# A change to a kernel

A Trainium2 kernel in raw Bass. Each change is traced through the code before it is run; then its result is given, and at the end why.

## The inputs

From the reference program:

~~~python
kernel_name = 'mk_xattn_ffn_d1_seqx_r8_f7d8eb'
~~~

The reference program's inputs, by name, type and shape:

~~~text
x: float32 [32, 56, 128]
ctx_1024: float32 [32, 1500, 128]
mask_BxSxS2_bf1: bool [32, 56, 1500]
L0_xattn_Wk: float32 [128, 128]
L0_xattn_bk: float32 [128]
L0_xattn_Wq: float32 [128, 128]
L0_xattn_bq: float32 [128]
L0_xattn_Wv: float32 [128, 128]
L0_xattn_bv: float32 [128]
L0_xattn_Wo: float32 [128, 128]
L0_xattn_bo: float32 [128]
L0_ffn_gate_w: float32 [128, 8]
L0_ffn_gate_b: float32 [8]
L0_ffn_w1: float32 [8, 128, 512]
L0_ffn_b1: float32 [8, 512]
L0_ffn_w2: float32 [8, 512, 128]
L0_ffn_b2: float32 [8, 128]
~~~

## The kernel

This version passes the check below. Parts that the changes do not touch are left out, as marked.

~~~python
from contextlib import ExitStack
import numpy as np
import concourse.bass as bass
from concourse import mybir
B, S, S2, D = 32, 56, 1500, 128
H, HD = 16, 8
E, FF, TOP_K = 8, 512, 2
CAP = int(1.25 * B * S / E)
FULL, REST, STACK = 2, 32, 4
SLOTS = 128 * FULL + REST
STACKS, RESTS = E // STACK, E // STACK + 1
HIDS = STACK + 1
PAD = 64
PAIRS = B // 2
GP = 2
GROUPS = PAIRS // GP
GT = GP * 2 * PAD
UNITS = 2 * PAIRS
KEYS = S + 1
HP = H // 2
SLAB, SLABS = 32, 4
SH = SLAB // HD
VW = 2 * (HD + 1)
# ... lines 24 to 36 stand in the diff
CHUNKS = [(n, 4) for n in range(0, PAIRS, 4)]
KQ = 4
KCH = 25
N_KCH = S2 // KQ // KCH
WARM_START, WARM_SCATTER, WARM_LANDING = 11, 14, 9
WARM_DRAIN = {16: (4, 5), 17: (6, 5), 18: (4,), 19: (4,), 20: (4,)}
CB_BEFORE, CB_VALID, CB_CAUSAL, CB_BASE, CB_ONE = 128, 256, 384, 384 + S, 384 + S + GP * E
CB = CB_ONE + 128
WQK_LAST, WQK_HEAD, WQK_EXPERT, WQK_TOKEN = 2 * D + 3, 2 * D + 3 + E, 2 * D + 3 + E + SH, 2 * D + 3 + 2 * E + SH
# ... lines 46 to 49 left out
WVO = WVO_BO + D
WG_GATE, WG_CENTRE, WG_BO = D, D + E, 2 * D + E
WG = WG_BO + 1
SCALE = float(1.0 / np.sqrt(np.float32(HD)))
# ... lines 54 to 74 stand in the diff
    if value <= 0:
        return
    eng.wait_ge(sem, value)
def hold(eng, passed):
    eng.sem_inc(passed, 1)
def build(nc, x, x_t, ctx_t, ctx, mask, wqk, wvo, wg, consts_b, w1, b1, w2, b2, out):
    f32, bf16, i32, u8 = mybir.dt.float32, mybir.dt.bfloat16, mybir.dt.int32, mybir.dt.uint8
    ALU, ACT, X = mybir.AluOpType, mybir.ActivationFunctionType, mybir.AxisListType.X
    add, sub, mult = ALU.add, ALU.subtract, ALU.mult
    with ExitStack() as stack:
        def sb(name, shape, dt=f32):
            return stack.enter_context(nc.sbuf_tensor(name, shape, dt))
        def sem(name):
            return stack.enter_context(nc.semaphore(name))
        def dram(name, shape, dt=f32):
            return nc.dram_tensor(name, shape, dt, kind="Internal").ap()
        slots_d = dram("slots_d", (E * SLOTS, REC))
        choice_d = dram("choice_d", (N_DST, D))
        sums_d = dram("sums_d", (KQ * B, D))
        ident = sb("ident", [128, 128])
        warm = sb("warm", [128, 512], bf16)
        cb = sb("cb", [128, CB], bf16)
        ident_b, before, valid = cb[:, 0:128], cb[:, CB_BEFORE:CB_BEFORE + 128], cb[:, CB_VALID:CB_VALID + 128]
        causal, base_row, one_row_b = cb[:, CB_CAUSAL:CB_CAUSAL + S], cb[0:1, CB_BASE:CB_BASE + GP * E], cb[0:1, CB_ONE:CB]
        wqk_s = sb("wqk_s", [128, WQK])
        bk_s, bv_s = wqk_s[:, 2 * D + 1:2 * D + 2], wqk_s[:, 2 * D + 2:2 * D + 3]
        last_slot, head_of = wqk_s[:, WQK_LAST:WQK_LAST + E], wqk_s[:, WQK_HEAD:WQK_HEAD + SH]
        expert_no, token = wqk_s[:, WQK_EXPERT:WQK_EXPERT + E], wqk_s[:, WQK_TOKEN:WQK_TOKEN + PAIRS]
# ... lines 103 to 109 stand in the diff
        wg_s = sb("wg_s", [128, WG])
        gate_c = sb("gate_c", [128, SLAB])
        gate_bo = sb("gate_bo", [128, 1])
        xT = sb("xT", [128, PAIRS * 128])
        gate_xT = sb("gate_xT", [128, 512])
        b1_s = sb("b1_s", [128, E, FC])
        b2_s = sb("b2_s", [128, E, D])
        xs = sb("xs", [128, PAIRS, D])
        x2 = sb("x2", [128, PAIRS, REC])
# ... lines 119 to 124 stand in the diff
        all_gone = sb("all_gone", [1, 1], i32)
        key_sum = sb("key_sum", [128, D])
# ... lines 127 to 133 stand in the diff
        head_keys = [sb(f"head_keys{i}", [128, SH, GT]) for i in range(2)]
        vals = [sb(f"vals{i}", [128, 2 * GP, HP, VW]) for i in range(2)]
        row_max = sb("row_max", [128, GP, H])
        probs = [sb(f"probs{p}", [128, H, PAD]) for p in range(GP)]
# ... lines 138 to 140 left out
        yT = sb("yT", [128, GT])
# ... lines 142 to 149 left out
        earlier = sb("earlier", [128, PAIRS, E], bf16)
# ... lines 151 to 153 left out
        slot_i = sb("slot_i", [128, TOP_K, PAIRS], i32)
# ... lines 155 to 157 left out
        xr = sb("xr", [128, RESTS, REC])
# ... lines 159 to 164 left out
        b2_rest = sb("b2_rest", [128, RESTS, D])
# ... lines 166 to 168 left out
        zeros, empty = sb("zeros", [128, ZC]), sb("empty", [128, ZR, REC])
        chosen = sb("chosen", [128, TOP_K, PAIRS, D])
        keys_c = chosen[:].rearrange("p k n d -> p (k n) d")[:, 0:KCH, :]
        score_p = stack.enter_context(nc.psum_tensor("score_p", [128, SLABS, 512], f32))
        bank = [score_p[:, i, :] for i in range(SLABS)]
        bank += [stack.enter_context(nc.psum_tensor(f"bank{i}", [128, 512], f32)) for i in range(SLABS, 8)]
        named = {b: t[:, :] for b, t in zip("ABCD", bank[4:8])}
        score_v = score_p[:, :, 0:SH * KEYS].rearrange("q i (h k) -> q i h k", k=KEYS)
        x_in = [sem(f"x_in{i}") for i in range(3)]
# ... lines 178 to 197 stand in the diff
        stat2_d, mv2_d, ve2_d, rs2_d = (sem(n) for n in ("stat2_d", "mv2_d", "ve2_d", "rs2_d"))
        logits_d, top_d, top_i_d, onehot_d, ratio_d, weigh_step, weigh_d, taken_d, earlier_d, place, slot_d, token_d, lower_d = (
            sem(n) for n in ("logits_d", "top_d", "top_i_d", "onehot_d", "ratio_d", "weigh_step", "weigh_d", "taken_d", "earlier_d",
                             "place", "slot_d", "token_d", "lower_d"))
        disp_out = sem("disp_out")
        w1_in, w2_in = sem("w1_in"), sem("w2_in")
        xg_in = [sem(f"xg_in{e}") for e in range(E)]
        xgn_d, xrn_d = sem("xgn_d"), sem("xrn_d")
        xgT_d, xgT_ev, up_d, hid_a, hid_v = (sem(n) for n in ("xgT_d", "xgT_ev", "up_d", "hid_a", "hid_v"))
# ... lines 207 to 210 left out
        rest_clear, comb_rest, comb_last = sem("rest_clear"), sem("comb_rest"), sem("comb_last")
# ... lines 212 to 218 left out
        def at(kind, t):
            return named[PLACE[kind, t][0]]
        def wait_filled(eng, kind, t):
            b, i = PLACE[kind, t]
            eng.wait_ge(filled[b], i + 1)
        def wait_emptied(eng, kind, t):
            b, i = PLACE[kind, t]
            eng.wait_ge(emptied[b], i + 1)
        def emptied_by(kind, t):
            return emptied[PLACE[kind, t][0]]
        def tile_in(sems, t):
            return sems[min(t, 2)]
# ... lines 231 to 290 left out
        def _(pool):
            gp = nc.gpsimd
            gp.memset(ident[:], 0.0).then_inc(const_step, 1)
            gp.memset(minus_half[:], -0.5).then_inc(const_step, 1)
            pool.wait_ge(const_step, 2)
            gp.affine_select(out=ident[:], in_=ident[:], compare_op=ALU.not_equal, fill=1.0, base=0,
                             pattern=[[-1, 128]], channel_multiplier=1).then_inc(ident_done, 1)
            gp.memset(minus_one[:], -1.0).then_inc(const_step, 1)
            gp.memset(mean[:], 0.0).then_inc(const_step, 1)
            gp.memset(earlier[:, 0, :], 0.0).then_inc(earlier_d, 1)
            for i in range(2):
# ... lines 302 to 316 stand in the diff
                with pool.If(flag > 0):
                    gp.memset(key_sum[:], 0.0).then_inc(slow_step, 1)
                    quarters = ctx.rearrange("b (w c k) d -> (b w) c k d", w=KQ, k=KCH)
                    with pool.Fori(0, N_KCH) as c:
                        pool.wait_ge(slow_step, c * KCH + 1)
                        pool.dma_start(keys_c, quarters[:, c]).then_inc(slow_dma, 16)
                        pool.wait_ge(slow_dma, c * 16 + 16)
                        hold(pool, passed["pool"])
# ... lines 325 to 343 left out
            def weigh(r):
                first, size = ROUTED[r]
                tiles = slice(first, first + size)
                pool.wait_ge(onehot_d, r + 1)
                pool.wait_ge(ratio_d, first + size)
                gp.tensor_scalar(den[:, tiles], ratio[:, tiles], 1.0, None, add).then_inc(weigh_step, 1)
                pool.wait_ge(weigh_step, 4 * r + 1)
                gp.tensor_tensor(weight[:, 0, tiles], den[:, tiles], minus_one[:, 0:size], ALU.pow).then_inc(weigh_step, 1)
                pool.wait_ge(weigh_step, 4 * r + 2)
                gp.tensor_tensor(weight[:, 1, tiles], weight[:, 0, tiles], ratio[:, tiles], mult).then_inc(weigh_step, 1)
                pool.wait_ge(weigh_step, 4 * r + 3)
                gp.tensor_tensor(shares[:, :, tiles], onehot[:, :, tiles],
                                 weight[:, :, tiles].unsqueeze(3).broadcast_to([128, TOP_K, size, E]), mult).then_inc(weigh_step, 1)
                pool.wait_ge(weigh_step, 4 * r + 4)
                gp.tensor_tensor(x2[:, tiles, WEIGHT:WEIGHT + E], shares[:, 0, tiles], shares[:, 1, tiles], add).then_inc(weigh_d, 1)
            def count(r):
                if r == len(ROUTED) - 1:
                    return
                first, size = ROUTED[r]
                pool.wait_ge(taken_d, r + 1)
# ... lines 364 to 416 stand in the diff
                                      in_offset=None, bounds_check=N_DST - 1, oob_is_err=False).then_inc(sem, 16)
            def send(e, i):
                if e == 0:
                    pool.wait_ge(choices_cleared, 16 * TOP_K)
# ... lines 421 to 424 left out
            def send_rest(k, rows, done, sem):
# ... lines 426 to 436 left out
        def _(act):
            sc = nc.scalar
            act.dma_start(wqk_s[:], wqk).then_inc(wqk_in, 16)
            act.dma_start(m8[:], mask).then_inc(mask_in, 16)
            act.dma_start(cb[:], consts_b).then_inc(consts_in, 16)
            act.dma_start(wvo_s[:], wvo).then_inc(wvo_in, 16)
            act.dma_start(wg_s[:], wg).then_inc(wg_in, 16)
            act.wait_ge(one_done, 1)
            sc.activation(rows_kept[:], one_row[0:1, 0:1], ACT.Exp).then_inc(table_in, 1)
            def empty_queries(t):
                wait_filled(act, "q", t)
# ... lines 448 to 461 stand in the diff
            def empty_v(t):
                if t == 0:
                    act.wait_ge(vals_clear, 3)
                wait_filled(act, "v", t)
                if t >= 2:
                    wait_filled(act, "mix", GP * (t - 1) - 1)
                projected = at("v", t)[:, 0:GT].rearrange("k (p h two d) -> k p h two d", p=GP, two=2, d=HD)
                for j in range(2):
                    for to in range(2):
                        last = sc.activation(vals[t % 2][PAD * to:PAD * (to + 1), j:2 * GP:2, :,
                                                         (HD + 1) * to:(HD + 1) * to + HD],
                                             projected[PAD * j:PAD * (j + 1), :, :, to, :], ACT.Copy)
                last.then_inc(emptied_by("v", t), 1)
# ... lines 475 to 480 left out
            def exponential(n):
                if not 0 <= n < PAIRS:
                    return
                for i, half in enumerate(("left", "right")):
                    wait_filled(act, half, n)
                    if n >= 2:
                        wait_filled(act, "mix", n - 2)
                    sc.activation(probsT[n % GP][:, 4 * i:4 * i + 4, :].rearrange("a h q -> a (h q)"), at(half, n), ACT.Exp)\
                        .then_inc(emptied_by(half, n), 1)
            def ratios(n):
                act.wait_ge(top_d, n + 1)
# ... lines 492 to 522 stand in the diff
                    sc.activation(gate_xT[:], at("gate_x", 0), ACT.Identity, bias=gate_bo[:]).then_inc(emptied_by("gate_x", 0), 1)
            act.wait_ge(wb_in, 32)
            act.wait_ge(disp_out, 16 * TOP_K * PAIRS)
            by_expert = slots_d.rearrange("(k c s) r -> k c s r", c=STACK, s=SLOTS)[:, :, 128 * FULL:]
            for k in range(STACKS):
                act.dma_start(xr[:, k], by_expert[k]).then_inc(xr_in, 16)
            act.dma_start(xr[0:REST, STACKS], by_expert[STACKS - 1, STACK - 1]).then_inc(xr_in, 16)
# ... lines 530 to 546 left out
            for c in (1, 3):
                load_upper(act, c)
            for c in (1, 3):
                store(act, c)
# ... lines 551 to 586 stand in the diff
                p = n % GP
# ... lines 588 to 593 stand in the diff
                dve.wait_ge(max_d, n + 1)
                ve.tensor_tensor(probs[p][:].rearrange("q (i h) k -> q i h k", h=SH)[:, :, :, 0:KEYS], score_v,
                                 largest.unsqueeze(3).broadcast_to([128, SLABS, SH, KEYS]), sub).then_inc(sub_d, 1)
            def divide(n):
# ... lines 598 to 600 left out
                wait_filled(dve, "mix", n)
# ... lines 602 to 619 left out
            def choose(n):
# ... lines 621 to 629 left out
                if n in LAST_OF:
                    r = LAST_OF[n]
                    first, size = ROUTED[r]
                    tiles = slice(first, first + size)
# ... lines 634 to 640 left out
            def slots(r):
                first, size = ROUTED[r]
                tiles = slice(first, first + size)
                wait_filled(dve, "rank", r)
                rank = at("rank", r)[:, 0:size * E].rearrange("q (p e) -> q p e", e=E)
                ve.tensor_tensor(over[:, tiles], rank, last_slot.unsqueeze(1).broadcast_to([128, size, E]), ALU.is_gt)\
                    .then_inc(place, 1)
                dve.wait_ge(place, 2 * r + 1)
                ve.scalar_tensor_tensor(slot_e[:, tiles], over[:, tiles], FAR, rank, mult, add).then_inc(emptied_by("rank", r), 1)
                wait_emptied(dve, "rank", r)
                ve.tensor_tensor(slot_k[:, :, tiles], onehot[:, :, tiles],
                                 slot_e[:, tiles].unsqueeze(1).broadcast_to([128, TOP_K, size, E]), mult).then_inc(place, 1)
# ... lines 653 to 664 stand in the diff
                ve.tensor_copy(gate_c[:, 0:E], at("gates", 0)[:, 0:E]).then_inc(emptied_by("gates", 0), 1)
            def gates_folded():
                dve.wait_ge(wvo_in, 16)
                wait_filled(dve, "gate_wo", 0)
                ve.tensor_copy(wvo_s[:, 2 * D:2 * D + E], at("gate_wo", 0)[:, 0:E]).then_inc(emptied_by("gate_wo", 0), 1)
                wait_filled(dve, "gate_bo", 0)
                ve.tensor_copy(gate_bo[:], at("gate_bo", 0)[:, 0:1]).then_inc(gate_bo_d, 1)
                dve.wait_ge(gate_bo_d, 1)
                dve.sem_inc(emptied_by("gate_bo", 0), 1)
# ... lines 674 to 678 left out
                dve.sem_inc(emptied_by("gate_t", 0), 1)
            ve.memset(warm[:], 1.0).then_inc(warm_done, 1)
            ve.memset(one_row[:], 1.0).then_inc(one_done, 1)
            for i in range(2):
                ve.memset(head_keys[i][:].rearrange("p h (b k) -> p h b k", k=PAD)[:, :, :, S], 0.0).then_inc(heads_clear, 1)
            for p in range(GP):
                ve.memset(probs[p][:, :, KEYS:PAD], GONE).then_inc(probs_clear, 1)
            ve.memset(gate_c[:], 0.0).then_inc(gate_clear, 1)
            dve.wait_ge(vals_clear, 2)
            for i in range(2):
                ve.memset(vals[i][0:PAD, :, :, HD], 1.0)
# ... lines 690 to 725 stand in the diff
                    gates_of_x()
                residual(n - 3)
# ... lines 728 to 735 stand in the diff
            def set_rest():
                dve.wait_ge(b2_rest_in, 16 * (E + 1))
                for k in range(RESTS):
                    first = WEIGHT + STACK * min(k, STACKS - 1)
                    ve.tensor_tensor(rest_own[:, k, :], xr[:, k, first:first + STACK], own_expert[:, k, :], mult)\
                        .then_inc(rest_step, 1)
                ve.tensor_tensor(rest_upper[:], xr[:, :, LOWER], row_expert, ALU.is_lt).then_inc(rest_step, 1)
# ... lines 743 to 801 left out
            for c, (n, size) in enumerate(CHUNKS):
                tiles = x2[:, n:n + size, 0:D]
                ve.tensor_tensor(tiles, tiles, chosen[:, 0, n:n + size, :], add).then_inc(lower_add, 1)
            for c, (n, size) in enumerate(CHUNKS):
                dve.wait_ge(upper_in[c], 16)
                dve.wait_ge(lower_add, c + 1)
                tiles = x2[:, n:n + size, 0:D]
                ve.tensor_tensor(tiles, tiles, chosen[:, 1, n:n + size, :], add).then_inc(out_d, 1)
        @block.tensor
        def _(pe):
            mm, tr = nc.tensor.matmul, nc.tensor.transpose
            def take(kind, t):
                b, i = PLACE[kind, t]
                wait(pe, emptied[b], i)
                return named[b]
            def fills(kind, t):
                return filled[PLACE[kind, t][0]]
            def keep_warm(n):
                for _ in range(n):
                    mm(bank[0], warm[:, 0:128], warm[:], start=True, stop=True)
# ... lines 822 to 831 stand in the diff
                last.then_inc(fills("norm", t), 1)
            def project_queries(t):
                if not 0 <= t < GROUPS:
                    return
                wait_emptied(pe, "norm", t)
                mm(take("q", t)[:, 0:GT], wqk_s[:, 0:D], xnT[t % 2][:], start=True, stop=True).then_inc(fills("q", t), 1)
            def project_keys(t):
                if not 0 <= t < GROUPS:
                    return
                pe.wait_ge(tile_in(ctx_in, t), 16)
                mm(take("k", t)[:, 0:2 * GP * S], wqk_s[:, D:2 * D], ctxT[:, 2 * GP * t:2 * GP * (t + 1), 0:S],
                   start=True, stop=True).then_inc(fills("k", t), 1)
            def values(t):
                if not 0 <= t < GROUPS:
# ... lines 846 to 852 stand in the diff
                    last = mm(to[:, D * p:D * (p + 1)], ctxT[:, 2 * n:2 * n + 2].rearrange("c j k -> c (j k)"),
                              wvo_s[:, 0:D], start=True, stop=True)
                last.then_inc(fills("v", t), 1)
            def scores(n):
                if not 0 <= n < PAIRS:
                    return
                t = n // GP
                if n == 0:
                    pe.wait_ge(consts_in, 16)
                    pe.wait_ge(bias_done, 2)
                    pe.wait_ge(heads_clear, 2)
                if n == GP:
                    pe.wait_ge(bias_late, 1)
                    pe.wait_ge(bias_gone, 1)
                wait(pe, sub_d, n)
# ... lines 868 to 876 stand in the diff
                        lanes = slice(SLAB * i, SLAB * (i + 1))
                        last = mm(score_v[PAD * j:PAD * (j + 1), i], queries[t % 2][lanes, first:first + PAD],
                                  head_keys[t % 2][lanes, :, first:first + KEYS], start=False, stop=True,
                                  skip_group_check=True)
                last.then_inc(score_d, 1)
            def transpose_probs(n):
# ... lines 883 to 888 left out
                for i, half in enumerate(("left", "right")):
                    to = take(half, n)
                    for h in range(4):
                        hp = 4 * i + h
                        last = tr(to[:, 128 * h:128 * (h + 1)], probs[p][:, 2 * hp:2 * hp + 2, :].rearrange("q h k -> q (h k)"),
                                  ident[:])
                    last.then_inc(fills(half, n), 1)
            def mix(n):
# ... lines 897 to 903 left out
                for hp in range(HP):
                    for j in range(2):
                        last = mm(to[PAD * j:PAD * (j + 1), VW * hp:VW * (hp + 1)],
# ... lines 907 to 922 left out
            def ranks(r):
                first, size = ROUTED[r]
# ... lines 925 to 933 left out
            def gates_centred():
                pe.wait_ge(wg_in, 16)
                mm(take("gates", 0)[:, 0:E], wg_s[:, WG_CENTRE:WG_CENTRE + D], wg_s[:, WG_GATE:WG_GATE + E], start=True, stop=True)\
                    .then_inc(fills("gates", 0), 1)
            def gates_folded():
# ... lines 939 to 941 left out
                for c in range(SLABS):
                    last = mm(to[SLAB * c:SLAB * (c + 1), 0:1], gate_c[:], wg_s[:, WG_BO:WG_BO + 1], start=True, stop=True,
# ... lines 944 to 947 left out
                for c in range(SLABS):
                    last = mm(to[SLAB * c:SLAB * (c + 1), :], gate_c[:], xT[:, 512 * c:512 * (c + 1)], start=True, stop=True,
                              skip_group_check=True)
                last.then_inc(fills("gate_x", 0), 1)
            def gates_of_x():
                wait_emptied(pe, "gate_x", 0)
                to = take("gate_t", 0)
                for i in range(4):
                    last = tr(to[:, 128 * i:128 * (i + 1)], gate_xT[:, 128 * i:128 * (i + 1)], ident[:])
                last.then_inc(fills("gate_t", 0), 1)
            pe.wait_ge(warm_done, 1)
            keep_warm(WARM_START)
            pe.wait_ge(wqk_in, 16)
# ... lines 961 to 993 stand in the diff
                    keep_warm(WARM_DRAIN[n][1])
                if n == 1:
                    gates_folded()
# ... lines 997 to 999 left out
            def transpose_slots(e, i):
# ... lines 1001 to 1004 left out
                for t in range(FULL):
                    last = tr(bank[4 + i][:, 128 * t:128 * (t + 1)], xg[:, e, t, 0:D], ident[:])
                last.then_inc(xgT_d, 1)
            def transpose_rest():
                pe.wait_ge(xrn_d, STACKS)
                for k in range(STACKS):
                    last = tr(bank[6][:, 128 * k:128 * (k + 1)], xr[:, k, 0:D], ident[:])
                last.then_inc(xrT_d, 1)
            def rest(k, experts):
                for f in range(FC):
                    for c, e in enumerate(experts):
                        last = mm(down_rest(k)[REST * c:REST * (c + 1), :], hid[e % HIDS][:, f, 128 * FULL:SLOTS],
# ... lines 1017 to 1066 left out
def kernel(x, ctx_1024, mask_BxSxS2_bf1, L0_xattn_Wk, L0_xattn_bk, L0_xattn_Wq, L0_xattn_bq, L0_xattn_Wv,
# ... lines 1068 to 1108 left out
    for name, a in arrays.items():
        a = np.ascontiguousarray(a)
        feed[f"{name}_in"] = a
        ins.append(nc.dram_tensor(f"{name}_in", a.shape, mybir.dt.from_np(a.dtype), kind="ExternalInput").ap())
# ... lines 1113 to 1116 left out
~~~

## The check

Each version is built for the chip and then run in the instruction-level simulator with its race detector on. The run must end, and the outputs must be finite and agree with the reference within bounds. A version can fail by a data race, a semaphore race, a deadlock, NaN or inf, wrong values, a read of memory that it has not written, or a refusal by the build. The simulator fills memory that was never written with NaN and refuses most reads of bytes that still belong to an earlier tile. The race detector takes semaphore waits and drains, with what follows from them, as order. Queue order serves between TensorE's matmuls and transposes, except in the row-tile case below; on another engine it does not order a compute instruction's write after an earlier compute instruction's read, whatever the distance. It also counts as data races, when nothing orders them, two engines on one PSUM bank and 32-partition quadrant, reads included; two matmuls from different row tiles of one tiling mode into one bank and quadrant; and two Pool instructions in which different Q7 cores both read or both write the same 16 partitions, the cores being counted from each operand's start partition. A wait on an engine's compute instruction covers its earlier compute instructions. Most reads of SBUF or PSUM bytes last written under another tensor's name are refused, padding included.

## Change 1, to the kernel above

~~~diff
--- before.py
+++ after.py
@@ -24,13 +24,12 @@
 FC = FF // 128
 WEIGHT, TOKEN, LOWER, MEAN, RSTD = D, D + E, D + E + 1, D + E + 2, D + E + 3
 REC = D + E + 4
-ROUTED = [(n, 2) for n in range(0, PAIRS - 2, 2)] + [(PAIRS - 2, 1), (PAIRS - 1, 1)]
+SINGLE = PAIRS - 4
+ROUTED = [(n, 2) for n in range(0, SINGLE, 2)] + [(n, 1) for n in range(SINGLE, PAIRS)]
+ROUTE_OF = {first + i: r for r, (first, size) in enumerate(ROUTED) for i in range(size)}
 LAST_OF = {first + size - 1: r for r, (first, size) in enumerate(ROUTED)}
-NORMED = [(0, 2), (2, 2), (4, 4), (8, 8)]
-BY_POOL = 4
-ON_VECTOR = 6
 TURNS = PAIRS + 5
-ZR, ZC = 6, 512
+ZR, ZC = 3, 512
 N_DST = TOP_K * PAIRS * 128
 FAR = 8192.0
 GONE = -1.0e30
@@ -54,21 +53,20 @@
 def bank_order():
     uses = {b: [] for b in "ABCD"}
     uses["A"] += [("k", 0)]
-    uses["D"] += [("norm", 0), ("norm", 1)]
-    uses["C"] += [("q", 0), ("gates", 0), ("v", 0)]
-    uses["B"] += [("kept", 0), ("mean", 0), ("gate_wo", 0), ("gate_bo", 0), ("gate_x", 0)]
-    for n in range(TURNS):
+    uses["D"] += [("norm", 0)]
+    uses["C"] += [("q", 0), ("gates", 0)]
+    uses["B"] += [("kept", 0), ("mean", 0), ("v", 0), ("gate_wo", 0), ("gate_bo", 0), ("gate_x", 0)]
+    uses["A"] += [("k", 1), ("norm", 1)]
+    for n in range(1, TURNS):
         g = n // 2
         turn = [("C", "left", n - 1), ("D", "right", n - 1), ("B", "y", n - 2)]
         turn += [("A", "k", g + 1)] if n % 2 == 0 else [("A", "q", g + 1)]
         turn += [("D", "rank", LAST_OF.get(n - 4, -1)), ("C", "mix", n - 1)]
-        turn += [("D", "norm", g + 2)] if n % 2 == 0 else [("A", "v", g + 1)]
-        turn += [("B", "out", n - 2)]
+        turn += [("D", "norm", g + 1)] if n % 2 == 0 else [("A", "v", g + 1)]
+        turn += [("D", "gate_t", 0 if n == 2 else -1), ("B", "out", n - 2)]
         for b, kind, t in turn:
             if 0 <= t < {"k": GROUPS, "q": GROUPS, "v": GROUPS, "norm": GROUPS, "rank": len(ROUTED)}.get(kind, PAIRS):
                 uses[b].append((kind, t))
-        if n == 2:
-            uses["D"].append(("gate_t", 0))
     return {use: (b, i) for b in uses for i, use in enumerate(uses[b])}
 PLACE = bank_order()
 def wait(eng, sem, value):
@@ -103,7 +101,7 @@
         row_expert, own_expert = wqk_s[:, WQK_ROW:WQK_ROW + RESTS], wqk_s[:, WQK_OWN:WQK].rearrange("p (k c) -> p k c", c=STACK)
         bqs = sb("bqs", [128, 1])
         bk_head = sb("bk_head", [128, SH])
-        minus_half, minus_one = sb("minus_half", [128, PAIRS]), sb("minus_one", [128, GP])
+        minus_half, minus_one = sb("minus_half", [128, GP]), sb("minus_one", [128, GP])
         one_row = sb("one_row", [1, 128])
         wvo_s = sb("wvo_s", [128, WVO])
         gate_b, bo_s = wvo_s[:, WVO_GB:WVO_GB + GP * E], wvo_s[:, WVO_BO:WVO]
@@ -119,6 +117,7 @@
         ctxT = sb("ctxT", [128, B, PAD])
         m8 = sb("m8", [128, PAIRS, S], u8)
         mc = sb("mc", [128, PAIRS, S], bf16)
+        mf = sb("mf", [128, PAIRS, S], bf16)
         some = sb("some", [128, PAIRS], bf16)
         bias = sb("bias", [128, PAIRS, PAD], bf16)
         rows_kept = sb("rows_kept", [1, 1])
@@ -127,7 +126,7 @@
         quarter = sb("quarter", [B, KQ, D])
         mean = sb("mean", [B, D])
         stat1, mv1 = sb("stat1", [128, PAIRS, 6]), sb("mv1", [128, PAIRS, 2])
-        ve1, rs1, nb1 = (sb(n, [128, PAIRS]) for n in ("ve1", "rs1", "nb1"))
+        ve1, rs1 = (sb(n, [128, PAIRS]) for n in ("ve1", "rs1"))
         xn = sb("xn", [128, PAIRS, D])
         xnT = [sb(f"xnT{i}", [128, GT]) for i in range(2)]
         queries = [sb(f"queries{i}", [128, GT]) for i in range(2)]
@@ -178,20 +177,21 @@
         ctx_in = [sem(f"ctx_in{i}") for i in range(3)]
         wqk_in, mask_in, wvo_in, wb_in, consts_in, wg_in, xT_in = (
             sem(n) for n in ("wqk_in", "mask_in", "wvo_in", "wb_in", "consts_in", "wg_in", "xT_in"))
-        mean_done, meanT_ev, slow_dma, slow_step = (sem(n) for n in ("mean_done", "meanT_ev", "slow_dma", "slow_step"))
+        mean_done, meanT_ev, meanT_rest, slow_dma, slow_step = (
+            sem(n) for n in ("mean_done", "meanT_ev", "meanT_rest", "slow_dma", "slow_step"))
         slots_cleared, choices_cleared, zeros_done, empties_done = (
             sem(n) for n in ("slots_cleared", "choices_cleared", "zeros_done", "empties_done"))
         passed = {n: sem(f"passed_{n}") for n in ("dve", "pool", "act")}
-        const_step, warm_done, one_done, bias_step, bias_done, bias_late, bias_gone, probs_clear, vals_clear = (
-            sem(n) for n in ("const_step", "warm_done", "one_done", "bias_step", "bias_done", "bias_late", "bias_gone",
+        const_step, warm_done, one_done, mask_d, mf_d, some_d, bias_done, bias_late, bias_gone, probs_clear, vals_clear = (
+            sem(n) for n in ("const_step", "warm_done", "one_done", "mask_d", "mf_d", "some_d", "bias_done", "bias_late", "bias_gone",
                              "probs_clear", "vals_clear"))
         table_in = sem("table_in")
         ident_done, heads_clear, bk_head_done = sem("ident_done"), sem("heads_clear"), sem("bk_head_done")
         flag_step, flag_done, bqs_done = (sem(n) for n in ("flag_step", "flag_done", "bqs_done"))
         gate_clear, gate_c_d, gate_wo_d, gate_bo_d, gate_xT_d, gate_x_d = (
             sem(n) for n in ("gate_clear", "gate_c_d", "gate_wo_d", "gate_bo_d", "gate_xT_d", "gate_x_d"))
-        stat1_d, mv1_d, ve1_d, rs1_d, nb1_d, xn_v, xn_g, xbo_d = (
-            sem(n) for n in ("stat1_d", "mv1_d", "ve1_d", "rs1_d", "nb1_d", "xn_v", "xn_g", "xbo_d"))
+        stat1_d, mv1_d, ve1_d, rs1_d, xn_v, xn_g, xbo_d, keys_first = (
+            sem(n) for n in ("stat1_d", "mv1_d", "ve1_d", "rs1_d", "xn_v", "xn_g", "xbo_d", "keys_first"))
         filled = {b: sem(f"filled_{b}") for b in "ABCD"}
         emptied = {b: sem(f"emptied_{b}") for b in "ABCD"}
         score_d, max_d, sub_d, rden_d = (sem(n) for n in ("score_d", "max_d", "sub_d", "rden_d"))
@@ -302,15 +302,22 @@
                 gp.memset(vals[i][:], 0.0).then_inc(vals_clear, 1)
             gp.memset(zeros[:], 0.0).then_inc(empties_done, 1)
             gp.memset(empty[:], 0.0).then_inc(zeros_done, 1)
-            def power1(i):
-                first, size = NORMED[i]
-                pool.wait_ge(ve1_d, i + 1)
-                gp.tensor_tensor(rs1[:, first:first + size], ve1[:, first:first + size], minus_half[:, 0:size], ALU.pow)\
-                    .then_inc(rs1_d, 1)
-            def normalise(n):
-                i = 2 if n < NORMED[3][0] else 3
-                pool.wait_ge(nb1_d, i - 1)
-                gp.tensor_scalar(xn[:, n, :], xs[:, n, :], rs1[:, n:n + 1], nb1[:, n:n + 1], mult, add).then_inc(xn_g, 1)
+            def keep(tiles):
+                n = tiles.stop - tiles.start
+                gp.tensor_copy(mf[:, tiles, :], m8[:, tiles, :]).then_inc(mf_d, 1)
+                pool.wait_ge(mf_d, 1 if tiles.start == 0 else 2)
+                gp.tensor_tensor(mc[:, tiles, :], mf[:, tiles, :], causal.unsqueeze(1).broadcast_to([128, n, S]), mult)\
+                    .then_inc(mask_d, 1)
+            def power1(t):
+                pairs = slice(GP * t, GP * (t + 1))
+                pool.wait_ge(ve1_d, t + 1)
+                gp.tensor_tensor(rs1[:, pairs], ve1[:, pairs], minus_half[:], ALU.pow).then_inc(rs1_d, 1)
+            def normalise(t):
+                power1(t)
+                pool.wait_ge(rs1_d, t + 1)
+                hold(pool, passed["pool"])
+                for n in range(GP * t, GP * (t + 1)):
+                    gp.tensor_scalar(xn[:, n, :], xs[:, n, :], mv1[:, n, 0:1], rs1[:, n:n + 1], sub, mult).then_inc(xn_g, 1)
             def means():
                 pool.wait_ge(flag_done, 1)
                 flag = pool.value_load(all_gone[0:1, 0:1], min_val=0, max_val=1)
@@ -364,53 +371,51 @@
                 for n in range(first, first + size):
                     pool.wait_ge(earlier_d, n + 1)
                     gp.tensor_tensor(earlier[:, n + 1, :], earlier[:, n, :], taken[:, n, :], add).then_inc(earlier_d, 1)
-            def scatter(r):
-                first, size = ROUTED[r]
+            def scatter(n, k):
+                r = ROUTE_OF[n]
+                if n == 0 and k == 0:
+                    pool.wait_ge(token_d, 1)
+                    pool.wait_ge(slots_cleared, 16)
                 pool.wait_ge(lower_d, r + 1)
-                pool.wait_ge(token_d, 1)
                 pool.wait_ge(weigh_d, r + 1)
                 pool.wait_ge(slot_d, r + 1)
                 hold(pool, passed["pool"])
-                if r == 0:
-                    pool.wait_ge(slots_cleared, 16)
-                for n in range(first, first + size):
-                    for k in range(TOP_K):
-                        gp.indirect_dma_start(
-                            out=slots_d, out_offset=bass.IndirectOffsetOnAxis(ap=slot_i[:, k, n:n + 1], axis=0),
-                            in_=x2[:, n, :], in_offset=None, bounds_check=E * SLOTS - 1,
-                            oob_is_err=False).then_inc(disp_out, 16)
+                gp.indirect_dma_start(
+                    out=slots_d, out_offset=bass.IndirectOffsetOnAxis(ap=slot_i[:, k, n:n + 1], axis=0),
+                    in_=x2[:, n, :], in_offset=None, bounds_check=E * SLOTS - 1, oob_is_err=False).then_inc(disp_out, 16)
             def add_bo(t):
                 gp.tensor_tensor(x2[:, GP * t:GP * (t + 1), 0:D], xs[:, GP * t:GP * (t + 1), :],
                                  bo_s.unsqueeze(1).broadcast_to([128, GP, D]), add).then_inc(xbo_d, 1)
             power1(0)
+            pool.wait_ge(mask_in, 16)
+            pool.wait_ge(consts_in, 16)
+            keep(slice(0, GP))
+            keep(slice(GP, PAIRS))
             pool.wait_ge(zeros_done, 1)
             gp.memset(empty[:, :, TOKEN], FAR).then_inc(empties_done, 1)
-            power1(1)
+            pool.wait_ge(wqk_in, 16)
+            gp.tensor_copy(x2[:, :, TOKEN], token).then_inc(token_d, 1)
             means()
-            power1(2)
-            gp.tensor_copy(x2[:, :, TOKEN], token).then_inc(token_d, 1)
             pool.wait_ge(wvo_in, 16)
-            pool.wait_ge(x_in[2], 16)
-            for n in range(BY_POOL, 2 * BY_POOL):
-                normalise(n)
-            add_bo(0)
-            power1(3)
-            for n in range(2 * BY_POOL, 3 * BY_POOL):
-                normalise(n)
-            add_bo(1)
-            for n in range(3 * BY_POOL, PAIRS):
-                normalise(n)
-            for t in range(2, GROUPS):
-                add_bo(t)
-            for n in range(3, TURNS):
-                if n - 3 < PAIRS:
+            for n in range(TURNS):
+                if 1 <= n + 1 < GROUPS:
+                    normalise(n + 1)
+                if n < GROUPS:
+                    add_bo(n)
+                if 0 <= n - 7 < SINGLE:
+                    wait_emptied(pool, "mix", min(n - 2, PAIRS - 1))
+                    scatter(n - 7, 1)
+                if 0 <= n - 3 < PAIRS:
                     power2(n - 3)
                 if n - 4 in LAST_OF:
-                    r = LAST_OF[n - 4]
-                    weigh(r)
-                    count(r)
-                if n - 5 in LAST_OF:
-                    scatter(LAST_OF[n - 5])
+                    weigh(LAST_OF[n - 4])
+                    count(LAST_OF[n - 4])
+                if 0 <= n - 6 < SINGLE:
+                    pool.wait_ge(max_d, min(n + 1, PAIRS))
+                    scatter(n - 6, 0)
+                if SINGLE <= n - 5 < PAIRS:
+                    for k in range(TOP_K):
+                        scatter(n - 5, k)
             def scatter_results(rows, where, sem):
                 hold(pool, passed["pool"])
                 gp.indirect_dma_start(out=choice_d, out_offset=bass.IndirectOffsetOnAxis(ap=where, axis=0), in_=rows,
@@ -448,14 +453,17 @@
                 wait(act, score_d, GP * (t - 1))
                 sc.activation(queries[t % 2][:], at("q", t)[:, 0:GT], ACT.Identity, bias=bqs[:], scale=SCALE)\
                     .then_inc(emptied_by("q", t), 1)
+            def copy_keys(t, first, size):
+                for h in range(SH):
+                    last = sc.activation(head_keys[t % 2][:, h, PAD * first:PAD * (first + size)]
+                                         .rearrange("p (b k) -> p b k", k=PAD)[:, :, 0:S],
+                                         at("k", t)[:, S * first:S * (first + size)].rearrange("p (b k) -> p b k", k=S),
+                                         ACT.Identity, bias=bk_head[:, h:h + 1], scale=head_of[:, h:h + 1])
+                return last
             def empty_keys(t):
                 wait_filled(act, "k", t)
                 wait(act, score_d, GP * (t - 1))
-                for h in range(SH):
-                    last = sc.activation(head_keys[t % 2][:, h, :].rearrange("p (b k) -> p b k", k=PAD)[:, :, 0:S],
-                                         at("k", t)[:, 0:2 * GP * S].rearrange("p (b k) -> p b k", k=S),
-                                         ACT.Identity, bias=bk_head[:, h:h + 1], scale=head_of[:, h:h + 1])
-                last.then_inc(emptied_by("k", t), 1)
+                copy_keys(t, 0, 2 * GP).then_inc(emptied_by("k", t), 1)
             def empty_norm(t):
                 wait_filled(act, "norm", t)
                 sc.activation(xnT[t % 2][:], at("norm", t)[:, 0:GT], ACT.Copy).then_inc(emptied_by("norm", t), 1)
@@ -492,31 +500,33 @@
                 sc.activation(ratio[:, n:n + 1], top[:, n, 0:1], ACT.Exp, bias=top[:, n, 1:2], scale=-1.0).then_inc(ratio_d, 1)
             act.wait_ge(wqk_in, 16)
             act.wait_ge(bk_head_done, 1)
-            empty_keys(0)
-            empty_norm(0)
-            act.wait_ge(bqs_done, 1)
-            empty_queries(0)
-            act.wait_ge(bias_step, 3)
+            wait_filled(act, "k", 0)
+            copy_keys(0, 0, 2).then_inc(keys_first, 1)
+            copy_keys(0, 2, 2).then_inc(emptied_by("k", 0), 1)
+            act.wait_ge(mask_d, 2)
             sc.activation(bias[:, GP:, 0:S], mc[:, GP:, :], ACT.Copy, bias=GONE, scale=-GONE).then_inc(bias_late, 1)
-            empty_norm(1)
-            for n in range(TURNS):
+            empty_keys(1)
+            wait_filled(act, "mean", 0)
+            sc.activation(ctxT[:, 0:4 * GP, S], at("mean", 0)[:, 0:4 * GP], ACT.Copy).then_inc(meanT_ev, 1)
+            for n in range(1, TURNS):
                 g = n // 2
+                if n == 1:
+                    empty_v(0)
                 exponential(n - 1)
                 if 0 <= n - 2 < PAIRS:
                     empty_y(n - 2)
                 if 0 <= n - 4 < PAIRS:
                     ratios(n - 4)
+                if n == 1:
+                    empty_norm(1)
                 if n % 2 == 0:
                     if g + 1 < GROUPS:
                         empty_keys(g + 1)
-                    if g + 2 < GROUPS:
-                        empty_norm(g + 2)
+                        empty_norm(g + 1)
                 else:
                     if g + 1 < GROUPS:
                         empty_queries(g + 1)
                         empty_v(g + 1)
-                if n == 0:
-                    empty_v(0)
                 if n == 1:
                     wait_filled(act, "gate_x", 0)
                     act.wait_ge(gate_bo_d, 1)
@@ -551,36 +561,30 @@
         @block.vector
         def _(dve):
             ve = nc.vector
-            def statistics1(i):
-                first, size = NORMED[i]
-                for t in sorted({min(n // GP, 2) for n in range(first, first + size)}):
-                    dve.wait_ge(x_in[t], 16)
+            def statistics1(t):
+                dve.wait_ge(tile_in(x_in, t), 16)
+                for n in range(GP * t, GP * (t + 1)):
+                    ve.bn_stats(stat1[:, n, :], xs[:, n, :]).then_inc(stat1_d, 1)
+                dve.wait_ge(stat1_d, GP * (t + 1))
                 hold(dve, passed["dve"])
-                for n in range(first, first + size):
-                    ve.bn_stats(stat1[:, n, :], xs[:, n, :]).then_inc(stat1_d, 1)
-                dve.wait_ge(stat1_d, first + size)
+                for n in range(GP * t, GP * (t + 1)):
+                    ve.bn_aggr(mv1[:, n, :], stat1[:, n, :]).then_inc(mv1_d, 1)
+                dve.wait_ge(mv1_d, GP * (t + 1))
+                pairs = slice(GP * t, GP * (t + 1))
+                ve.tensor_scalar(ve1[:, pairs], mv1[:, pairs, 1], 1e-5, None, add).then_inc(ve1_d, 1)
+            def normalise(t):
+                dve.wait_ge(rs1_d, t + 1)
                 hold(dve, passed["dve"])
-                for n in range(first, first + size):
-                    ve.bn_aggr(mv1[:, n, :], stat1[:, n, :]).then_inc(mv1_d, 1)
-                dve.wait_ge(mv1_d, first + size)
-                ve.tensor_scalar(ve1[:, first:first + size], mv1[:, first:first + size, 1], 1e-5, None, add).then_inc(ve1_d, 1)
-            def normalise(i):
-                first, size = NORMED[i]
-                dve.wait_ge(rs1_d, i + 1)
-                hold(dve, passed["dve"])
-                for n in range(first, first + size):
+                for n in range(GP * t, GP * (t + 1)):
                     ve.tensor_scalar(xn[:, n, :], xs[:, n, :], mv1[:, n, 0:1], rs1[:, n:n + 1], sub, mult).then_inc(xn_v, 1)
-            def shift1(i):
-                first, size = NORMED[i]
-                dve.wait_ge(rs1_d, i + 1)
-                ve.scalar_tensor_tensor(nb1[:, first:first + size], mv1[:, first:first + size, 0], -1.0,
-                                        rs1[:, first:first + size], mult, mult).then_inc(nb1_d, 1)
-            def keep(tiles, step):
-                n = tiles.stop - tiles.start
-                ve.tensor_tensor(mc[:, tiles, :], m8[:, tiles, :], causal.unsqueeze(1).broadcast_to([128, n, S]), mult)\
-                    .then_inc(bias_step, 1)
-                dve.wait_ge(bias_step, step + 1)
-                ve.reduce_max(some[:, tiles], mc[:, tiles, :], X).then_inc(bias_step, 1)
+            def any_kept(tiles, step):
+                dve.wait_ge(mask_d, step + 1)
+                ve.reduce_max(some[:, tiles], mc[:, tiles, :], X).then_inc(some_d, 1)
+            def flag():
+                wait_filled(dve, "kept", 0)
+                ve.reduce_sum(rows_kept[:], at("kept", 0)[0:1, 0:PAIRS], X).then_inc(emptied_by("kept", 0), 1)
+                wait_emptied(dve, "kept", 0)
+                ve.tensor_scalar(all_gone[:], rows_kept[:], B * S - 0.5, None, ALU.is_lt).then_inc(flag_done, 1)
             def softmax(n):
                 if not 0 <= n < PAIRS:
                     return
@@ -588,6 +592,8 @@
                 largest = row_max[:, p, :].rearrange("q (i h) -> q i h", h=SH)
                 dve.wait_ge(score_d, n + 1)
                 ve.reduce_max(largest, score_v, X).then_inc(max_d, 1)
+                if n == 0:
+                    flag()
                 if n >= 2:
                     wait_filled(dve, "left", n - 2)
                     wait_filled(dve, "right", n - 2)
@@ -653,12 +659,13 @@
                 dve.wait_ge(place, 2 * r + 2)
                 with nc.allow_low_precision(reason="slots are whole numbers, summed in float32"):
                     ve.reduce_sum(slot_i[:, :, tiles], slot_k[:, :, tiles], X).then_inc(slot_d, 1)
-            def mean_column(batches, last):
+            def mean_rest():
+                dve.wait_ge(ctx_in[2], 16)
                 wait_filled(dve, "mean", 0)
-                ve.tensor_copy(ctxT[:, batches, S], at("mean", 0)[:, batches]).then_inc(meanT_ev, 1)
-                if last:
-                    dve.wait_ge(meanT_ev, 2)
-                    dve.sem_inc(emptied_by("mean", 0), 1)
+                ve.tensor_copy(ctxT[:, 4 * GP:, S], at("mean", 0)[:, 4 * GP:B]).then_inc(meanT_rest, 1)
+                dve.wait_ge(meanT_rest, 1)
+                dve.wait_ge(meanT_ev, 1)
+                dve.sem_inc(emptied_by("mean", 0), 1)
             def gates_centred():
                 dve.wait_ge(gate_clear, 1)
                 wait_filled(dve, "gates", 0)
@@ -690,36 +697,27 @@
                 last = ve.memset(vals[i][PAD:128, :, :, VW - 1], 1.0)
             last.then_inc(vals_clear, 1)
             statistics1(0)
+            normalise(0)
             dve.wait_ge(wqk_in, 16)
             ve.tensor_scalar(bk_head[:], head_of, bk_s, None, mult).then_inc(bk_head_done, 1)
             ve.tensor_scalar(bqs[:], wqk_s[:, 2 * D:2 * D + 1], SCALE, None, mult).then_inc(bqs_done, 1)
-            normalise(0)
-            statistics1(1)
-            dve.wait_ge(mask_in, 16)
-            dve.wait_ge(consts_in, 16)
-            keep(slice(0, GP), 0)
+            wait_filled(dve, "norm", 0)
+            ve.tensor_copy(xnT[0][:], at("norm", 0)[:, 0:GT]).then_inc(emptied_by("norm", 0), 1)
+            any_kept(slice(0, GP), 0)
             ve.tensor_scalar(bias[:, 0:GP, 0:S], mc[:, 0:GP, :], -1.0, -GONE, add, mult).then_inc(bias_done, 1)
-            dve.wait_ge(bias_step, 2)
+            dve.wait_ge(some_d, 1)
             ve.tensor_scalar(bias[:, 0:GP, S], some[:, 0:GP], GONE, None, mult).then_inc(bias_done, 1)
-            normalise(1)
-            keep(slice(GP, PAIRS), 2)
-            dve.wait_ge(bias_step, 4)
+            wait_filled(dve, "q", 0)
+            dve.wait_ge(bqs_done, 1)
+            hold(dve, passed["dve"])
+            ve.tensor_scalar(queries[0][:], at("q", 0)[:, 0:GT], SCALE, bqs[:], mult, add).then_inc(emptied_by("q", 0), 1)
+            any_kept(slice(GP, PAIRS), 1)
+            dve.wait_ge(some_d, 2)
             ve.tensor_scalar(bias[:, GP:, S], some[:, GP:], GONE, None, mult).then_inc(bias_gone, 1)
             softmax(0)
-            wait_filled(dve, "kept", 0)
-            ve.reduce_sum(rows_kept[:], at("kept", 0)[0:1, 0:PAIRS], X).then_inc(emptied_by("kept", 0), 1)
-            wait_emptied(dve, "kept", 0)
-            ve.tensor_scalar(all_gone[:], rows_kept[:], B * S - 0.5, None, ALU.is_lt).then_inc(flag_done, 1)
-            statistics1(2)
             gates_centred()
-            shift1(2)
-            dve.wait_ge(ctx_in[0], 16)
-            dve.wait_ge(ctx_in[1], 16)
-            mean_column(slice(0, 4 * GP), False)
-            dve.wait_ge(ctx_in[2], 16)
-            mean_column(slice(4 * GP, B), True)
-            ve.memset(xr[:, STACKS, :], 0.0).then_inc(rest_clear, 1)
-            ve.memset(b2_rest[:, STACKS, :], 0.0).then_inc(rest_clear, 1)
+            statistics1(1)
+            mean_rest()
             for n in range(1, TURNS):
                 divide(n - 2)
                 if n == 3:
@@ -728,8 +726,11 @@
                 softmax(n)
                 if n == 1:
                     gates_folded()
-                    statistics1(3)
-                    shift1(3)
+                if n + 1 < GROUPS:
+                    statistics1(n + 1)
+                if n == GROUPS:
+                    ve.memset(xr[:, STACKS, :], 0.0).then_inc(rest_clear, 1)
+                    ve.memset(b2_rest[:, STACKS, :], 0.0).then_inc(rest_clear, 1)
                 if n - 4 in LAST_OF:
                     slots(LAST_OF[n - 4])
                 choose(n - 3)
@@ -822,10 +823,10 @@
             def norm(t):
                 if not 0 <= t < GROUPS:
                     return
-                if GP * t < BY_POOL:
-                    pe.wait_ge(xn_v, GP * (t + 1))
+                if t == 0:
+                    pe.wait_ge(xn_v, GP)
                 else:
-                    pe.wait_ge(xn_g, GP * (t + 1) - BY_POOL)
+                    pe.wait_ge(xn_g, GP * t)
                 to = take("norm", t)
                 for p in range(GP):
                     last = tr(to[:, 128 * p:128 * (p + 1)], xn[:, GP * t + p, :], ident[:])
@@ -846,7 +847,7 @@
                     return
                 if t == 0:
                     pe.wait_ge(wvo_in, 16)
-                pe.wait_ge(meanT_ev, 1 if t < 2 else 2)
+                pe.wait_ge(meanT_ev if t < 2 else meanT_rest, 1)
                 to = take("v", t)
                 for p in range(GP):
                     n = GP * t + p
@@ -868,9 +869,13 @@
                 for i in range(SLABS):
                     mm(score_v[:, i], ident_b, bias[:, n, 0:KEYS].unsqueeze(1).broadcast_to([128, SH, KEYS]),
                        start=True, stop=False, skip_group_check=True)
-                if n % GP == 0:
+                if n == 0 or n == 1:
+                    wait_emptied(pe, "k" if n else "q", 0)
+                elif n % GP == 0:
                     wait_emptied(pe, "k", t)
                     wait_emptied(pe, "q", t)
+                if n == 0:
+                    pe.wait_ge(keys_first, 1)
                 for j in range(2):
                     first = 128 * (n % GP) + PAD * j
                     for i in range(SLABS):
@@ -961,33 +966,36 @@
             project_keys(0)
             pe.wait_ge(ident_done, 1)
             norm(0)
+            keep_warm(1)
             project_queries(0)
+            keep_warm(1)
             scores(0)
-            norm(1)
-            pe.wait_ge(bias_step, 4)
+            pe.wait_ge(some_d, 2)
             mm(take("kept", 0)[0:1, 0:PAIRS], valid[:, 0:1], some[:], start=True, stop=True).then_inc(fills("kept", 0), 1)
-            for n in range(TURNS):
+            project_keys(1)
+            gates_centred()
+            pe.wait_ge(mean_done, 1)
+            tr(take("mean", 0)[:, 0:B], mean[:], ident[0:B, 0:B]).then_inc(fills("mean", 0), 1)
+            for n in range(1, TURNS):
                 g = n // 2
-                if n:
-                    scores(n)
+                scores(n)
+                if n == 1:
+                    values(0)
                 transpose_probs(n - 1)
                 turn_y(n - 2)
+                if n == 1:
+                    norm(1)
                 if n % 2 == 0:
                     project_keys(g + 1)
                 else:
                     project_queries(g + 1)
-                if n == 0:
-                    gates_centred()
-                    pe.wait_ge(mean_done, 1)
-                    tr(take("mean", 0)[:, 0:B], mean[:], ident[0:B, 0:B]).then_inc(fills("mean", 0), 1)
-                    values(0)
                 if n in WARM_DRAIN:
                     keep_warm(WARM_DRAIN[n][0])
                 if n - 4 in LAST_OF:
                     ranks(LAST_OF[n - 4])
                 mix(n - 1)
                 if n % 2 == 0:
-                    norm(g + 2)
+                    norm(g + 1)
                 else:
                     values(g + 1)
                 if n in WARM_DRAIN and len(WARM_DRAIN[n]) > 1:
~~~

### Trace

1. The diff, hunk by hunk.
   - Constants: ROUTED becomes pairs up to tile 12, then singles. NORMED, BY_POOL and ON_VECTOR go, and ZR is 3.
   - bank_order: D drops an early norm; ("v",0) moves from C to B behind mean; A gains ("k",1),("norm",1); the loop starts at 1.
   - Buffers: minus_half shrinks to [128, 2], mf is added, nb1 goes.
   - Semaphores: mask_d, mf_d, some_d, keys_first and meanT_rest are added.
   - Pool: keep, power1, normalise, single-tile scatter, new main loop.
   - Act: split copy of k0, first mean columns, reordered prologue.
   - Vector: statistics per pair, flag, mean_rest, new prologue.
   - Tensor: norm waits, values waits, scores waits, reordered prologue.

2. Routing counts. PAIRS is 16 and SINGLE is 12, so ROUTED holds (0,2)...(10,2) as r = 0..5, then (12,1)...(15,1) as r = 6..9. LAST_OF is {1:0, 3:1, ..., 11:5, 12:6, ..., 15:9}. Scatter calls: n-6 in 0..11 covers k=0 at turns 6..17; n-7 in 0..11 covers k=1 at turns 7..18; n-5 in 12..15 covers both k at turns 17..20. The total is 12+12+8 = 32 calls, 512 increments, which matches `16 * TOP_K * PAIRS`. TURNS is 21, so all turns exist.

3. Does scatter(0,0) wait for something issued later on Pool? At turn 6 it needs weigh_d 1; weigh(0) runs at turn 5 (n-4 = 1). For pair 10,11 (r=5), weigh runs at turn 15 and scatter(10,0) at turn 16. For tile 12, weigh runs at turn 16 and scatter at 17. For tile 15, weigh runs at 19 and scatter at 20. Each wait is on earlier work.

4. PE bank sequence against PLACE. A is k0, k1, norm1, then q1, v1. PE issues project_keys(0), project_keys(1), then in turn 1 norm(1), project_queries(1), mix(0), values(1). That matches A. C is q0, gates, left0, mix0. B is kept, mean, v0, gate_wo, gate_bo, gate_x. PE issues kept, mean, values(0) in turn 1, then the gate folds from left-out bodies. D is norm0, right0, and at turn 2 right1, norm2, gate_t. PE's even-turn norm(g+1) gives norm(2) at turn 2. The placement agrees.

5. Does the prologue deadlock? PE's scores(0) needs q0 emptied, bias_done 2 and keys_first 1. DVE does statistics1(0), then normalise(0) waits rs1_d 1 from Pool's power1(0), which needs only ve1_d 1. DVE then waits norm0 filled, which needs xn_v 2, already posted. any_kept waits mask_d 1 from Pool's keep, which waits two input DMAs. q0 is filled after norm0 is emptied. Act's copy_keys posts keys_first after k0 fills. scores(0) proceeds.

6. Next: PE waits some_d 2. DVE posts it in any_kept(slice(GP, PAIRS), 1), ahead of softmax(0), and mask_d 2 comes from Pool's second keep. kept is then filled. DVE's flag runs inside softmax(0), after max_d, and posts flag_done. Pool's means() proceeds and, by PE's wait, posts mean_done. gates_centred on PE takes C after q0 is emptied. DVE's gates_centred then ends, statistics1(1) posts ve1_d 2, and Pool's normalise(1) at n=0 can run after means(). No cycle shows.

7. New operands on Pool: mf, mc and m8 are SBUF; no GpSimd operand is PSUM. mc is written from mf after mf_d, each core on the same partitions. minus_half [128, 2] matches the [128, 2] slices. mf values are whole 0 or 1 in bf16. `keep` reads causal, which sits in cb, after consts_in. These are legal.

8. Keys and bias. copy_keys(0,0,2) writes columns 0..127 and posts keys_first; scores(0) reads first = 0 and 64 with 57 keys each, within 0..127. scores(1) waits "k",0 emptied, so the second half is landed. `sc.activation(bias[:, GP:, 0:S]` follows mask_d 2, and scores(2) waits bias_late and bias_gone. This closes.

9. The mean. PE transposes into one tile: `tr(take("mean", 0)[:, 0:B], mean[:], ...)`, which is bank B, partitions 0..127, columns 0..31. Act runs `wait_filled(act, "mean", 0)` then `sc.activation(ctxT[:, 0:4 * GP, S], at("mean", 0)[:, 0:4 * GP], ACT.Copy).then_inc(meanT_ev, 1)`: it reads columns 0..7. DVE runs `dve.wait_ge(ctx_in[2], 16)`, `wait_filled(dve, "mean", 0)`, then `ve.tensor_copy(ctxT[:, 4 * GP:, S], at("mean", 0)[:, 4 * GP:B]).then_inc(meanT_rest, 1)`: it reads columns 8..31. Columns differ, but bank and all four quadrants are the same.

10. Does anything order these two reads? DVE's `dve.wait_ge(meanT_ev, 1)` stands after its tensor_copy, before the `sem_inc` on emptied. It protects the bank's next user, v0, and not the copy itself. Act has no wait on meanT_rest before its copy. Looking for an indirect chain into DVE: before mean_rest DVE waits score_d 1 (which needs Act's keys_first only), kept filled, gates filled, x_in[1] and filled B at 2. filled mean comes from PE after mean_done; PE's waits before it are k0 emptied by Act through project_keys(1), which is earlier than Act's mean copy. None includes meanT_ev.

11. The reverse chain: Act's mean copy follows empty_keys(1) and mean filled. DVE's copy comes after the same fill, and no signal issued after DVE's copy is awaited by Act before its own copy. Both start on the same increment of filled B. The Trainium skill's PSUM page says any two of the three engines on one bank and quadrant collide, a ScalarE read with a VectorE read included, disjoint columns too. The removed mean_column had both copies on DVE, so this pairing is new.

12. Remaining places. values(t) waits meanT_ev for t<2, covering batches 0..7, and meanT_rest for t≥2. norm(t) waits xn_g GP*t: normalise(1) gives 2 and norm(1) needs 2; norm(7) needs 14. The xr and b2_rest memsets now run at turn 8; the left-out Act lines wait rest_clear or not, which cannot be settled here.

13. Weighing: counts, bank order and prologue progress hold. The mean bank is read by ScalarE and VectorE with only a common predecessor, on every schedule unordered. The forecast is a data race, reported as a PSUM bank conflict in bank B.

Verdict before the run: it fails with a data race (chance of passing: 6 in 100).

### Result

The version failed with a data race.

~~~text
PsumBankConflict: PSUM bank conflict (core 0): DVE READ(bank5) and the earlier Activation READ(bank5) both use PSUM bank 5, partitions 0-31, and nothing orders them: the earlier instruction is Activation instruction #20 and engine DVE is only synchronized with Activation instructions through #14.
Prior Instruction I-854 : ACT Activation wait:S[filled_B]>=2 out=[dt.float32@ctxT_set+56:[[2048, 128], [64, 8]]] in=[dt.float32@bank5_set:[[512, 128], [1, 8]], 0, 1, 0] func=ActivationFunctionType.Copy  update:S[meanT_ev]++1
Current Instruction I-1275 : DVE TensorCopy wait:S[filled_B]>=2 out=[dt.float32@ctxT_set+568:[[2048, 128], [64, 24]]] in=[dt.float32@bank5_set+8:[[512, 128], [1, 24]]]  update:S[meanT_rest]++1
~~~

## Trying a fix

Step 10 found it. I-854 is Act's mean copy, I-1275 the copy in `mean_rest`; both wait only for filled_B>=2 and read bank5, which is B. DVE knows Activation only through #14, not #20. The `meanT_ev` wait must stand before DVE's copy.

~~~diff
--- before.py
+++ after.py
@@ -663,7 +663,7 @@
                 dve.wait_ge(ctx_in[2], 16)
                 wait_filled(dve, "mean", 0)
+                dve.wait_ge(meanT_ev, 1)
                 ve.tensor_copy(ctxT[:, 4 * GP:, S], at("mean", 0)[:, 4 * GP:B]).then_inc(meanT_rest, 1)
                 dve.wait_ge(meanT_rest, 1)
-                dve.wait_ge(meanT_ev, 1)
                 dve.sem_inc(emptied_by("mean", 0), 1)
             def gates_centred():
~~~

`meanT_ev` completes Act's read before DVE starts its own, and the emptied signal still follows both. Act reaches its copy through mask_d 2, k1 and the mean fill; none needs DVE work after `mean_rest`, so no cycle arises. No count or buffer changes. The remaining risk is a second fault in the reordered turns, such as the new scatter waits or the later clearing of `xr`, partly in left-out lines. Passing is likely. Chance of passing: 83 in 100.

The patched version passed the check.

The run confirms that the moved wait closes the conflict and that no second fault stood behind it in the check; the patched version was not run on a chip. The patch cures the fault: Act's read completes before DVE's starts. It gives up only the overlap of those two reads, which the bank does not allow; the split of the mean between engines stays. The printed code shows no other place to mend.

## Why change 1 failed

The deciding rule, in the check's text and the Trainium skill's PSUM page, is that two engines on one bank and quadrant conflict, reads included. Before the change, both copies stood in `mean_column` on one engine, DVE, so no two engines read the mean from the bank. The page gives error 1004 and mostly wrong data for colliding reads on trn2. A chip would be harmed if the two reads overlapped; this kernel's timing there was not run.

The trace in hindsight. The forecast was right. Steps 9 to 11 decided it: the column split, the late `meanT_ev` wait and the missing chain in either direction. Step 3's "Each wait is on earlier work" rests partly on left-out lines, since the producer of `lower_d` is not printed. Step 4 relied on "gate folds from left-out bodies", and step 12 left the `rest_clear` waits open. The patched version passes without touching those places, which settles these doubts for the simulator's check. For `xr` the printed lines do settle the order: DVE clears it at turn 8, the last scatters wait for later `slot_d` counts, and Act loads `xr` only after all of `disp_out`; only the load of `b2_rest` is not printed. Step 8's "writes columns 0..127" is too wide: `copy_keys(0, 0, 2)` writes columns 0..55 and 64..119. The 57th key columns that `scores(0)` reads, 56 and 120, hold the zeros that `heads_clear` signals, so its conclusion stands. The trace named no second fault, and none showed.

To carry over. When a change puts accesses of two engines, reads included, on one PSUM bank and 32-partition quadrant, check that a wait, direct or through other engines, places one access after the other's completion; disjoint columns and a shared wait on the fill do not order them.
